# A change to a kernel

A Trainium2 kernel in raw Bass. Each change is traced through the code before it is run; then its result is given, and at the end why.

## The inputs

The reference program's inputs, by name, type and shape:

~~~text
L0_attn_x: float32 [2, 512, 256]
L0_attn_Wq: float32 [2048, 256]
L0_attn_Wk: float32 [2048, 256]
L0_attn_Wv: float32 [2048, 256]
L0_attn_Wo: float32 [256, 2048]
L0_ffn_router_w: float32 [32, 256]
L0_ffn_gate_w: float32 [32, 96, 256]
L0_ffn_up_w: float32 [32, 96, 256]
L0_ffn_down_w: float32 [32, 256, 96]
L1_attn_w_norm: float32 [256]
L1_attn_W_in: float32 [256, 1024]
L1_attn_conv_w: float32 [4, 512]
L1_attn_conv_b: float32 [512]
L1_attn_W_xp: float32 [512, 160]
L1_attn_W_dt: float32 [128, 512]
L1_attn_b_dt: float32 [512]
L1_attn_A_log: float32 [512, 16]
L1_attn_D: float32 [512]
L1_attn_W_out: float32 [512, 256]
L1_ffn_gate_cp: float32 [2033]
L1_ffn_up_cp: float32 [2033]
L1_ffn_down_cp: float32 [2033]
L2_attn_nu_log: float32 [32]
L2_attn_theta_log: float32 [32]
L2_attn_B_re: float32 [32, 256]
L2_attn_B_im: float32 [32, 256]
L2_attn_C_re: float32 [256, 32]
L2_attn_C_im: float32 [256, 32]
L2_attn_D: float32 [256]
L2_ffn_lut: float32 [16]
L2_ffn_gate_idx: int32 [688, 256]
L2_ffn_up_idx: int32 [688, 256]
L2_ffn_down_idx: int32 [256, 688]
L3_attn_w_q: float32 [256, 2048]
L3_attn_b_q: float32 [2048]
L3_attn_w_k: float32 [256, 2048]
L3_attn_b_k: float32 [2048]
L3_attn_w_v: float32 [256, 2048]
L3_attn_b_v: float32 [2048]
L3_attn_w_o: float32 [2048, 256]
L3_attn_b_o: float32 [256]
L3_ffn_router_scale: float32 [256]
L3_ffn_gate_w: float32 [256, 8]
L3_ffn_gate_up: float32 [8, 256, 512]
L3_ffn_down: float32 [8, 256, 256]
L3_ffn_per_expert_scale: float32 [8]
~~~

## The kernel

This version passes the check below. Parts that the changes do not touch are left out, as marked.

~~~python
from contextlib import ExitStack
import numpy as np
import concourse.bass as bass
from concourse import mybir
FP32 = mybir.dt.float32
FP32R = mybir.dt.float32r
BF16 = mybir.dt.bfloat16
INT32 = mybir.dt.int32
ACT = mybir.ActivationFunctionType
ALU = mybir.AluOpType
AXIS = mybir.AxisListType
P = 128
BATCH, T, D = 2, 512, 256
NT = T // P
KD = D // P
HEADS, HD = 16, 128
PAIRS = HEADS // 2
LOOP = 4
QK_SCALE = float(HD) ** -0.5
# ... lines 20 to 25 left out
CH, NS, RANK, TAPS = 512, 16, 128, 4
# ... lines 27 to 40 left out
        self.sem = ctx.enter_context(nc.semaphore(name))
        self.base = 0
    def at(self, n):
        return self.base + n
# ... lines 45 to 57 left out
class Machine:
    def __init__(self, nc, ctx, dram):
# ... lines 60 to 65 left out
        self.xnT_parts_of = [[sb(f"xnT_{part}0", [P, KD, T], FP32R) for part in ("high", "low")], None]
# ... lines 67 to 74 left out
        self.ident = sb("ident", [P, P])
# ... lines 76 to 84 left out
        self.banks = ctx.enter_context(nc.psum_tensor("banks", [P, 6, 512], FP32))
    def hold_parts(self, stage_ctx):
        sb = self.local(stage_ctx)
        self.xnT_parts_of[1] = [sb(f"xnT_{part}1", [P, KD, T], FP32R) for part in ("high", "low")]
# ... lines 89 to 95 left out
    def lend_heads(self):
        high, low = self.xnT_parts_of[1]
        qkT = self.xn[:].rearrange("p t d -> p (t d)").rearrange("p (w c) -> p w c", w=2)
        return [[high[:, i], low[:, i]] for i in range(2)], qkT
# ... lines 100 to 147 left out
        last = nc.tensor.matmul(out, left[a], right[b], start=start and n == 0, stop=stop and n == 2, **kw)
# ... lines 149 to 155 left out
def transition(m, ctx):
# ... lines 157 to 164 left out
    constants = [
        (m.ident[:], dram["ident"]), (m.ident_bf[:], dram["ident_bf"]), (m.mask_bf[:], dram["mask_bf"]),
# ... lines 167 to 177 left out
    def scalar(act):
        act.wait_ge(loaded.sem, loaded.at(16 * len(constants)))
        chain = Chain(act, act_chain)
        nc.scalar.preload_act_table_set("natural_log_exp_and_others")
        chain.all(nc.scalar.activation(lru[:, 0:1], lru_in[:, 0:1], ACT.Abs))
        chain.all(nc.scalar.activation(lru[:, 1:2], lru[:, 0:1], ACT.Exp, scale=-1.0))
# ... lines 184 to 188 left out
        nc.scalar.activation(lru[:, 7:8], lru[:, 6:7], ACT.Exp, scale=-1.0).then_inc(lru_act.sem, 1)
# ... lines 190 to 196 left out
        chain = Chain(dve, lru_chain)
# ... lines 198 to 225 left out
def powers(m, ctx):
# ... lines 227 to 231 left out
    def gpsimd(pool):
        chain = Chain(pool, lru_chain)
        multiply = lambda out, a, b: nc.gpsimd.tensor_tensor(out, a, b, ALU.mult)
# ... lines 235 to 260 left out
        self.loaded, self.chain = m.sig("points_loaded"), m.sig("pool_chain")
# ... lines 262 to 274 left out
        chain = Chain(pool, self.chain)
# ... lines 276 to 299 left out
class RowsBeside:
    def __init__(self, spline, bank):
        self.m, self.rows, self.bank = spline.m, spline.rows, bank
        self.turned, self.stored = self.m.sig("rows_turned"), self.m.sig("turned_stored")
    def tensor(self, pe, n, half):
# ... lines 305 to 307 left out
        for w in ((0, 1), (2,))[half]:
            for k in range(KD):
                at = ((w % 2) * 2 + k) * P
                last = nc.tensor.transpose(m.banks[:, self.bank, at:at + P], self.rows[:, n, w, k * P:(k + 1) * P],
                                           m.ident[:])
        last.then_inc(self.turned.sem, 1)
    def scalar(self, act, n, half):
        nc, m = self.m.nc, self.m
        act.wait_ge(self.turned.sem, self.turned.at(2 * n + half + 1))
# ... lines 317 to 328 left out
    def close(self):
        self.turned.close(16)
        self.stored.close(16)
class TableWeights:
    LINKS = 4 + 4 + 4
    def __init__(self, m, sb, first, lent=None):
        self.m, self.at = m, first
# ... lines 336 to 341 left out
        self.table, self.delta = sb("table", [P, LUT]), sb("delta", [P, LUT // 2])
        self.carrier = sb("carrier", [P, 4])
        self.bits_ready, self.leaves_ready = m.sig("bits_ready"), m.sig("leaves_ready")
        self.loaded, self.chain = m.sig("table_loaded"), m.sig("table_chain")
# ... lines 346 to 350 left out
    def start(self, sp):
        sp.dma_start(self.table[:], self.m.dram["lut"].broadcast_to([P, LUT])).then_inc(self.loaded.sem, 16)
    def first(self, dve):
        dve.wait_ge(self.loaded.sem, self.loaded.at(16))
        low, high = (self.table[:].rearrange("p (j e) -> p e j", e=2)[:, e] for e in range(2))
        self.m.nc.vector.tensor_tensor(self.delta[:], high, low, ALU.subtract).then_inc(self.loaded.sem, 1)
    def part(self, dve, g, par, pair, quarter):
        nc, chain = self.m.nc, Chain(dve, self.chain, self.LINKS * g)
        carry = lambda n: nc.vector.memset(self.carrier[:, n:n + 1], 0.0)
        chain.n = (0, 4, 4, 8)[quarter]
# ... lines 361 to 386 left out
    def leaves_of(self, act, g, half):
# ... lines 388 to 390 left out
        for j in range(4 * half, 4 * half + 4):
            last = nc.scalar.activation(self.leaves[j], self.bits[0], ACT.Identity, scale=self.delta[:, j:j + 1],
                                        bias=self.table[:, 2 * j:2 * j + 1])
        last.then_inc(self.leaves_ready.sem, 1)
    def close(self):
# ... lines 396 to 398 left out
        self.chain.close(GROUPS * self.LINKS)
# ... lines 400 to 409 left out
class Norm:
    def __init__(self, m, b, layer, banks, xn_free=None):
        self.m, self.b, self.layer, self.banks, self.xn_free = m, b, layer, banks, xn_free
# ... lines 413 to 416 left out
        self.turned, self.high_ready, self.low_ready = m.sig("ln_turned"), m.sig("xnT_high"), m.sig("xnT_low")
# ... lines 418 to 423 left out
        self.chain = None
    def stats(self, dve):
        m, nc = self.m, self.m.nc
        self.chain = chain = Chain(dve, self.ln_chain)
# ... lines 428 to 436 left out
        last = nc.vector.tensor_scalar(m.rs[:, 0, 0], variance, 1e-5, None, ALU.add)
# ... lines 438 to 449 left out
    def scale(self, dve):
        m, nc, chain = self.m, self.m.nc, self.chain
        dve.wait_ge(self.stepped.sem, self.stepped.at(1))
        dve.wait_ge(self.rooted.sem, self.rooted.at(1))
        reciprocal_root(nc, chain, self.roots)
        if self.xn_free:
            dve.wait_ge(*self.xn_free)
        for t in range(NT):
            last = nc.vector.tensor_scalar(m.xn[:, t], self.x[:, t], m.mv[:, t, 0:1], m.rs[:, 3, 0, t:t + 1],
                                           ALU.subtract, ALU.mult)
            last.then_inc(self.normed.sem, 1)
        if self.with_rms:
            chain.all(nc.vector.tensor_copy(self.rms[:], m.rs[:, 3, 1]))
    def turn(self, pe, k):
        m, nc = self.m, self.m.nc
        if k and self.banks[0] == self.banks[1]:
            pe.wait_ge(self.high_ready.sem, self.high_ready.at(k))
            if self.split:
                pe.wait_ge(self.low_ready.sem, self.low_ready.at(k))
        for t in range(NT):
            pe.wait_ge(self.normed.sem, self.normed.at(t + 1))
            last = nc.tensor.transpose(m.banks[:, self.banks[k], t * P:(t + 1) * P], m.xn[:, t, k * P:(k + 1) * P],
                                       m.ident[:])
        last.then_inc(self.turned.sem, 1)
    def store(self, act, k):
        nc, bank = self.m.nc, self.m.banks[:, self.banks[k], :]
        act.wait_ge(self.turned.sem, self.turned.at(k + 1))
        last = nc.scalar.activation(self.xnT[:, k], bank, ACT.Copy)
# ... lines 478 to 480 left out
    def low(self, dve, k):
        dve.wait_ge(self.high_ready.sem, self.high_ready.at(k + 1))
        high, low = (part[:, k] for part in self.parts)
        self.m.nc.vector.tensor_tensor(low, self.m.banks[:, self.banks[k], :], high.bitcast(FP32), ALU.subtract)\
          .then_inc(self.low_ready.sem, 1)
    def roots_early(self, dve):
        m, nc, chain = self.m, self.m.nc, self.chain
# ... lines 488 to 494 left out
    def scale_scalar(self, act):
# ... lines 496 to 498 left out
        for t in range(NT):
            m.nc.scalar.activation(m.xn[:, t], self.x[:, t], ACT.Identity, scale=m.rs[:, 3, 0, t:t + 1],
# ... lines 501 to 504 left out
    def scale_again(self, dve):
        dve.wait_ge(self.turned.sem, self.turned.at(KD))
# ... lines 507 to 510 left out
    def scale_again_scalar(self, act):
        act.wait_ge(self.turned.sem, self.turned.at(KD))
        act.wait_ge(self.added.sem, self.added.at(1))
        for t in range(NT):
            xn = self.m.xn[:, t]
            self.m.nc.scalar.activation(xn, xn, ACT.Copy, scale=self.rms[:, t:t + 1]).then_inc(self.scaled.sem, 1)
    def turn_again(self, pe, k):
# ... lines 518 to 522 left out
        for t in range(NT):
            pe.wait_ge(self.scaled.sem, self.scaled.at(t + 1))
            last = m.nc.tensor.transpose(m.banks[:, self.banks[k], t * P:(t + 1) * P],
                                         m.xn[:, t, k * P:(k + 1) * P], m.ident[:])
        last.then_inc(self.turned_again.sem, 1)
    def store_again(self, act, k):
        m = self.m
        act.wait_ge(self.turned_again.sem, self.turned_again.at(k + 1))
        m.nc.scalar.activation(m.xmT[k], m.banks[:, self.banks[k], :], ACT.Copy, scale=m.w_norm[:, k:k + 1])\
         .then_inc(self.stored_again.sem, 1)
    def vector(self, dve, phase):
        if phase == 0:
            self.stats(dve)
        if phase == 2:
            self.scale(dve)
        if phase == 4 and self.split:
            self.low(dve, 0)
        if phase == 6 and self.split:
            self.low(dve, 1)
# ... lines 542 to 554 left out
    def tensor(self, pe, phase):
        one = self.banks[0] == self.banks[1]
        if phase == 3:
            self.turn(pe, 0)
        if phase == (5 if one else 3):
            self.turn(pe, 1)
# ... lines 561 to 564 left out
    def close(self):
        for s, n in ((self.stepped, 1), (self.rooted, 1), (self.normed, NT), (self.turned, KD),
# ... lines 567 to 573 left out
    def stage(self, beside_root):
        def vector(dve):
            self.stats(dve)
            self.scale(dve)
            self.low(dve, 0)
            self.low(dve, 1)
# ... lines 580 to 584 left out
        def tensor(pe):
            self.turn(pe, 0)
            self.turn(pe, 1)
# ... lines 588 to 595 left out
class HeadBuffers:
    def __init__(self, m, layer, ctx, lent=None):
# ... lines 598 to 602 left out
        self.parts = [[sb(f"head_{part}{i}", [P, self.QK + D], FP32R) for part in ("high", "low")] for i in range(2)]
        if lent is None:
            self.values_parts = [[sb(f"values_{part}{i}", [P, self.VALUES], FP32R) for part in ("high", "low")]
# ... lines 606 to 612 left out
    def lend_mlp(self, F, R):
        two = lambda a, cols: [a[:, i * cols:(i + 1) * cols] for i in range(2)]
        turned = lambda a: [b.rearrange("p (r c) -> p r c", c=P) for b in two(a, R * P)]
        return two(self.probs, F), two(self.probsT, F), turned(self.parts[0][0]), turned(self.parts[0][1])
# ... lines 617 to 623 left out
def attention(m, layer, ctx, spline=None, ahead=None, buffers=None, norm_here=False):
# ... lines 625 to 633 left out
    qk_projected, v_projected, scored = m.sig("qk_projected"), m.sig("v_projected"), m.sig("scored")
    turned, attended, added = m.sig("turned"), m.sig("attended"), m.sig("head_added")
    qk_ready, qk_rest_ready, max_ready = m.sig("qk_ready"), m.sig("qk_rest_ready"), m.sig("max_ready")
    exp_ready, probs_ready, v_ready = m.sig("exp_ready"), m.sig("probs_ready"), m.sig("v_ready")
    probsT_ready, y_ready, dve_chain = m.sig("probsT_ready"), m.sig("y_ready"), m.sig("dve_chain")
# ... lines 639 to 662 left out
    halves_until = lambda h, c: h + 3 if not (isinstance(h, int) and h >= HEADS - 2) else HEADS
    def score_tile(i):
        b, at = SCORE_AT[i]
        return m.banks[:, b, at:at + (i + 1) * P]
    def prob_tile(i):
        return probs[:, PROB_AT[i]:PROB_AT[i] + (i + 1) * P]
# ... lines 669 to 719 left out
    def sync(sp):
        def reload(h, c, pair):
# ... lines 722 to 724 left out
            if c % 2 == 0 and not (isinstance(pair, int) and pair + 2 >= PAIRS):
# ... lines 726 to 730 left out
        for h in range(HEADS - LOOP, HEADS - 2):
            reload(h, h % LOOP, h // 2)
        if ahead and ahead.load_first:
            ahead.load_first(sp)
    def tensor(pe):
        def project_qk(par):
            for which in range(2):
                for k in range(KD):
                    at = (which * KD + k) * HD
                    last = exact_product(nc, qk_psum[:, which], [a[:, at:at + HD] for a in parts[par]],
                                         [a[:, k] for a in m.xnT_parts], k == 0, k == KD - 1)
                last.then_inc(qk_projected.sem, 1)
        def project_v(half, par):
            for t in (2 * half, 2 * half + 1):
                out = v_psum[:, (t % 2) * 2 * HD:(t % 2 + 1) * 2 * HD]
                for k in range(KD):
                    last = exact_product(nc, out, [a[:, k, t * P:(t + 1) * P] for a in m.xnT_parts],
                                         [a[:, k * 2 * HD:(k + 1) * 2 * HD] for a in values_parts[par]],
                                         k == 0, k == KD - 1)
            last.then_inc(v_projected.sem, 1)
        def project(h, par):
            pe.wait_ge(qk_split.sem, qk_split.at(h + 1))
            project_qk(par)
        def score():
            for i in (3, 2, 1, 0):
                out = score_tile(i)
                q, key = slice(i * P, (i + 1) * P), slice(0, (i + 1) * P)
                if rotary:
                    nc.tensor.matmul(out, qkT[:, 0, q], qkT[:, 1, key], start=True, stop=False)
                else:
                    exact_product(nc, out, [a[:, 0, q] for a in (qkT, qkT_low)],
                                  [a[:, 1, key] for a in (qkT, qkT_low)], True, False)
                last = nc.tensor.matmul(out[:, i * P:(i + 1) * P], m.ident_bf[:], m.mask_bf[:],
# ... lines 764 to 777 stand in the diff
                                     [a[:, QK:] for a in parts[par]], False, False, skip_group_check=True)
            return last
        def add_head(par):
            add_tiles(par, range(NT)).then_inc(added.sem, 1)
        def attend(h, c):
            columns = slice(c % 2 * HD, (c % 2 + 1) * HD)
            mine = v[c // 2 % 2]
            for k in range(NT):
                if k < 3:
                    pe.wait_ge(probsT_ready.sem, probsT_ready.at(3 * h + k + 1))
                    if not rotary:
                        pe.wait_ge(probsT_low.sem, probsT_low.at(3 * h + k + 1))
                if rotary:
                    last = nc.tensor.matmul(v_psum[:, k * P:T], mine[:, k, columns], turned_tile(k),
                                            start=k == 0, stop=k == NT - 1)
                else:
                    last = exact_product(nc, v_psum[:, k * P:T],
                                         [mine[:, k, columns], v_lows[c // 2 % 2][:, k, columns]],
                                         [turned_tile(k), turned_tile(k, probsT_lows)], k == 0, k == NT - 1)
            last.then_inc(attended.sem, 1)
        def step(h, c, pair):
            first, final = isinstance(h, int) and h == 0, isinstance(h, int) and h == HEADS - 1
            with_values = not (isinstance(h, int) and h >= HEADS - 2)
            par = c % 2
            pe.wait_ge(qk_ready.sem, qk_ready.at(h + 1))
            if rotary:
                pe.wait_ge(qk_rest_ready.sem, qk_rest_ready.at(h + 1))
            if not first:
                pe.wait_ge(probsT_ready.sem, probsT_ready.at(3 * h))
                if not rotary:
                    pe.wait_ge(probsT_low.sem, probsT_low.at(3 * h))
            score()
            if not final:
                project(h + 1, 1 - par)
            elif ahead:
                ahead.route(pe)
            if first:
                pe.wait_ge(v_ready.sem, v_ready.at(2))
                if not rotary:
                    pe.wait_ge(v_low.sem, v_low.at(2))
            else:
                pe.wait_ge(y_ready.sem, y_ready.at(h))
                pe.wait_ge(y_low.sem, y_low.at(h))
            if with_values:
                pe.wait_ge(values_split.sem, values_split.at(pair + 2))
                project_v(par, (c // 2 + 1) % 2)
# ... lines 824 to 831 stand in the diff
            if not rotary:
                pe.wait_ge(v_low.sem, v_low.at(halves_until(h, c)))
            attend(h, c)
        pe.sem_inc(added.sem, 1)
        if norm_here:
            wait_xnT(m, pe)
        project(0, 0)
        pe.wait_ge(values_split.sem, values_split.at(1))
        project_v(0, 0)
        if rotary:
            clear_acc(m, pe)
        else:
            pe.wait_ge(rope_loaded.sem, rope_loaded.at(32))
            for h in range(2):
                nc.tensor.matmul(m.acc[:, h, :], one_row[:], bo_row[:].unsqueeze(1).broadcast_to([1, 2, D]),
                                 start=True, stop=False, skip_group_check=True)
        pe.wait_ge(v_ready.sem, v_ready.at(1))
        if not rotary:
            pe.wait_ge(v_low.sem, v_low.at(1))
        project_v(1, 0)
        step(0, 0, 0)
        with pe.Fori(0, HEADS // LOOP - 1) as i:
            for c in range(1, LOOP + 1):
                step(LOOP * i + c, c % LOOP, 2 * i + c // 2)
        for h in range(HEADS - LOOP + 1, HEADS):
            step(h, h % LOOP, h // 2)
        pe.wait_ge(y_ready.sem, y_ready.at(HEADS))
        pe.wait_ge(y_low.sem, y_low.at(HEADS))
        pe.wait_ge(wo_split.sem, wo_split.at(HEADS))
        add_head(1)
    def vector(dve):
        def low_of_qk(h, which):
            dve.wait_ge(qk_high.sem, qk_high.at(2 * h + which + 1))
# ... lines 865 to 867 left out
        def low_of_turned(h, k):
            at, cols = TURNED_BANKS[k]
            dve.wait_ge(probsT_ready.sem, probsT_ready.at(3 * h + k + 1))
            nc.vector.tensor_tensor(probsT_lows[:, at:at + cols], m.banks[:, k, 0:cols],
                                    probsT[:, at:at + cols].bitcast(FP32), ALU.subtract)\
              .then_inc(probsT_low.sem, 1)
        def turn(h, which, chain):
            dve.wait_ge(qk_projected.sem, qk_projected.at(2 * h + which + 1))
            for to, of in ((0, 32), (32, 0)):
                chain.link(nc.vector.tensor_tensor(rot[to:to + 32, which], qk_psum[of:of + 32, which],
                                                   rope_sin[of:of + 32], ALU.mult))
        def turn_rest(h, chain):
            turn(h, 1, chain)
            cos = rope_cos[:].unsqueeze(1).broadcast_to([64, 2, T])
            chain.wait()
            chain.link(nc.vector.tensor_tensor(qk_psum[0:64], qk_psum[0:64], cos, ALU.mult))
            chain.wait()
            nc.vector.tensor_tensor(qkT[0:64], rot[:], qk_psum[0:64], ALU.add).then_inc(qk_ready.sem, 1)
        def spread_v(n, half, par):
            if not rotary:
                dve.wait_ge(v_ready.sem, v_ready.at(n + 1))
                pair_of = lambda a: a[:, 2 * half:2 * half + 2].rearrange("p t c -> p (t c)")
                nc.vector.tensor_tensor(pair_of(v_lows[par]), v_psum, pair_of(v[par]).bitcast(FP32), ALU.subtract)\
                  .then_inc(v_low.sem, 1)
        def softmax(h, chain, next_turned=False):
            def negate(tiles):
                chain.wait()
                nc.vector.tensor_scalar(neg_max[:, tiles], row_max[:, tiles], -QK_SCALE, None, ALU.mult)\
                  .then_inc(max_ready.sem, 1)
            def scale(n, tiles):
                dve.wait_ge(exp_ready.sem, exp_ready.at(2 * h + n + 1))
                chain.all(nc.vector.reciprocal(row_inv[:, tiles], row_sum[:, tiles]))
                for i in (tiles.stop - 1, tiles.start):
                    last = nc.vector.tensor_scalar(prob_tile(i), prob_tile(i), row_inv[:, i:i + 1], None, ALU.mult)
                return last
            for n, i in enumerate((3, 2, 1, 0)):
                if n < 3:
                    dve.wait_ge(scored.sem, scored.at(3 * h + n + 1))
# ... lines 906 to 912 stand in the diff
        def store_low(h):
            dve.wait_ge(y_ready.sem, y_ready.at(h + 1))
            if rotary:
                last = nc.vector.scalar_tensor_tensor(yT_low[:], v_psum, 1.0 / 3.0, yT[:].bitcast(FP32),
                                                      ALU.mult, ALU.subtract)
            else:
                last = nc.vector.scalar_tensor_tensor(yT_low[:], v_psum, bias_of(h, 2), yT[:].bitcast(FP32),
                                                      ALU.add, ALU.subtract)
            last.then_inc(y_low.sem, 1)
        per = CHAIN_QK + CHAIN_SOFTMAX
        def head(h, c):
            at = CHAIN_QK + per * h
            chain = Chain(dve, dve_chain, at)
            softmax(h, chain, rotary)
            if rotary:
                turn_rest(h + 1, chain)
                store_low(h)
                return
            if not (isinstance(h, int) and h >= HEADS - 2):
                spread_v(h + 2, c % 2, (c // 2 + 1) % 2)
            low_of_qk(h + 1, 0)
            low_of_turned(h, 0)
            low_of_qk(h + 1, 1).then_inc(qk_ready.sem, 1)
            low_of_turned(h, 1)
            low_of_turned(h, 2)
            store_low(h)
        if rotary:
            dve.wait_ge(rope_loaded.sem, rope_loaded.at(32))
            chain = Chain(dve, dve_chain)
            turn(0, 0, chain)
            turn_rest(0, chain)
        else:
            dve.wait_ge(bias_loaded.sem, bias_loaded.at(16))
# ... lines 946 to 953 left out
                head(LOOP * i + c, c)
        for h in range(HEADS - LOOP, HEADS - 1):
            head(h, h % LOOP)
        softmax(HEADS - 1, Chain(dve, dve_chain, CHAIN_QK + per * (HEADS - 1)))
        if ahead:
            ahead.choose(dve)
        if not rotary:
            for k in range(len(TURNED_BANKS)):
                low_of_turned(HEADS - 1, k)
        store_low(HEADS - 1)
        if ahead and ahead.weigh:
            ahead.weigh(dve)
    def scalar(act):
        def spread_rest(h):
            if rotary:
                act.wait_ge(qk_projected.sem, qk_projected.at(2 * h + 2))
                nc.scalar.activation(qkT[64:P], qk_psum[64:P], ACT.Copy).then_inc(qk_rest_ready.sem, 1)
            else:
                for which in range(2):
                    act.wait_ge(qk_projected.sem, qk_projected.at(2 * h + which + 1))
                    nc.scalar.activation(qkT[:, which], qk_psum[:, which], ACT.Identity,
                                         bias=bias_of(h, which)).then_inc(qk_high.sem, 1)
        def store_v(n, half, par):
            act.wait_ge(v_projected.sem, v_projected.at(n + 1))
            out = v[par][:, 2 * half:2 * half + 2].rearrange("p t c -> p (t c)")
            nc.scalar.activation(out, v_psum, ACT.Copy).then_inc(v_ready.sem, 1)
        def exponentials(h):
            for n, i in enumerate((3, 2, 1, 0)):
                if n < 3:
                    act.wait_ge(max_ready.sem, max_ready.at(3 * h + n + 1))
                last = nc.scalar.activation(prob_tile(i), score_tile(i), ACT.Exp, bias=neg_max[:, i:i + 1],
                                            scale=QK_SCALE, accum_out=row_sum[:, i:i + 1])
                if i in (2, 0):
# ... lines 987 to 993 stand in the diff
            act.wait_ge(attended.sem, attended.at(h + 1))
            if rotary:
                nc.scalar.activation(yT[:], v_psum, ACT.Copy, scale=1.0 / 3.0).then_inc(y_ready.sem, 1)
            else:
                nc.scalar.activation(yT[:], v_psum, ACT.Identity, bias=bias_of(h, 2)).then_inc(y_ready.sem, 1)
        def high_wo(h, par):
            act.wait_ge(added.sem, added.at(h))
            nc.scalar.activation(parts[par][0][:, QK:], raw[par][:, QK:], ACT.Copy).then_inc(wo_high.sem, 1)
        def head(h, c, turn_of):
            par = c % 2
            last_heads = isinstance(h, int) and h >= HEADS - 2
            exponentials(h)
            spread_rest(h + 1)
            if not last_heads:
                store_v(h + 2, par, (c // 2 + 1) % 2)
            store_turned(h)
            if not last_heads:
                high_qk(act, par, 2 * turn_of + c // 2 + 2)
                if par == 0 and not (isinstance(h, int) and h >= HEADS - 4):
                    high_values(act, c // 2 % 2, turn_of + 2)
            store_y(h)
            high_wo(h + 1, 1 - par)
        if not rotary:
            act.wait_ge(bias_loaded.sem, bias_loaded.at(16))
        spread_rest(0)
        store_v(0, 0, 0)
        store_v(1, 1, 0)
        with act.Fori(0, HEADS // LOOP - 1) as i:
            for c in range(LOOP):
                head(LOOP * i + c, c, i)
        for h in range(HEADS - LOOP, HEADS - 1):
            head(h, h % LOOP, h // LOOP)
        if ahead:
            ahead.first_high(act)
        exponentials(HEADS - 1)
        if ahead and ahead.second_high:
            ahead.second_high(act)
        store_turned(HEADS - 1)
        store_y(HEADS - 1)
        if ahead and ahead.exponent:
            ahead.exponent(act)
    def gpsimd(pool):
        def lows(h, c, pair):
            low_qk(pool, h + 2, c % 2)
            if c % 2 == 0 and not (isinstance(pair, int) and pair + 2 >= PAIRS):
                low_values(pool, pair + 2, c // 2 % 2)
            low_wo(pool, h + 1, 1 - c % 2)
        if spline:
            spline.make(pool, lambda h: lows(h, h % LOOP, h // 2) if h < HEADS - 2 else None)
        else:
            with pool.Fori(0, HEADS // LOOP - 1) as i:
                for c in range(LOOP):
                    lows(LOOP * i + c, c, 2 * i + c // 2)
            for h in range(HEADS - LOOP, HEADS - 2):
# ... lines 1048 to 1059 stand in the diff
            s.close(HEADS)
        for s in (values_high, values_split):
            s.close(PAIRS)
        rope_loaded.close(32)
        if rotary:
            qk_rest_ready.close(HEADS)
        else:
            bias_loaded.close(16)
            qk_high.close(2 * HEADS)
            v_low.close(HEADS)
            probsT_low.close(3 * HEADS)
        for s in loaded:
            s.close(16 * HEADS // 2)
        for s in values_loaded:
            s.close(16 * PAIRS // 2)
    return (Stage(sync=first_sync, scalar=first_scalar, gpsimd=first_gpsimd),
            Stage(close, sync, tensor, vector, scalar, gpsimd))
def head_rows(dram, h):
    return dram[bass.ds(h, 1)].rearrange("a p f -> (a p) f")
class Hidden:
    def __init__(self, groups, cols, rows, experts, act):
        self.groups, self.cols, self.rows, self.experts, self.act = groups, cols, rows, experts, act
        self.one_bank = 2 * cols <= 512
class MlpSteps:
    def __init__(self, multiply, turn, add, activate, store_turned, store_low, gate, close, act_out, hidden):
        self.multiply, self.turn, self.add, self.activate = multiply, turn, add, activate
        self.store_turned, self.store_low, self.gate, self.close = store_turned, store_low, gate, close
        self.act_out, self.hidden = act_out, hidden
def gated_mlp_engines(m, shape, sb, first_bank, gate_up, down, scale_of, split, turned_banks=2, lent=None):
    nc = m.nc
    gate_done, gated, hidden_ready = m.sig("gate_up_done"), m.sig("gated"), m.sig("hidden_ready")
    hidden_turned, hiddenT_ready, added = m.sig("hidden_turned"), m.sig("hiddenT_ready"), m.sig("group_added")
    F, R = shape.cols, len(shape.rows)
# ... lines 1093 to 1109 left out
    def multiply(t, par, gpar):
        gate, up, both = gate_up_psum(par)
        if split:
            outs = [both] if both is not None else [gate, up]
            for w, out in enumerate(outs):
                for k in range(KD):
                    left = [part[:, k, t * P:(t + 1) * P] for part in m.xnT_parts]
                    right = [part if both is not None else part[:, w] for part in gate_up(gpar, k)]
# ... lines 1118 to 1120 left out
        if both is not None:
            for k in range(KD):
                last = nc.tensor.matmul(both, m.xnT[:, k, t * P:(t + 1) * P], gate_up(gpar, k),
                                        start=k == 0, stop=k == KD - 1)
        else:
            for w, out in enumerate((gate, up)):
                for k in range(KD):
                    last = nc.tensor.matmul(out, m.xnT[:, k, t * P:(t + 1) * P], gate_up(gpar, k)[:, w],
                                            start=k == 0, stop=k == KD - 1)
        last.then_inc(gate_done.sem, 1)
    def turn(pe, n, par, bank=None):
        bank = par if bank is None else bank
        pe.wait_ge(hidden_ready.sem, hidden_ready.at(n + 1))
        if turned_banks == 1 and not (isinstance(n, int) and n == 0):
            pe.wait_ge(hiddenT_ready.sem, hiddenT_ready.at(n))
            pe.wait_ge(low_ready.sem, low_ready.at(n))
        for r, rows in enumerate(shape.rows):
            last = nc.tensor.transpose(turned_psum(bank)[0:rows, r], hidden[par][:, r * P:r * P + rows], m.ident[:])
        last.then_inc(hidden_turned.sem, 1)
    def add(pe, n, t, par, gpar):
        pe.wait_ge(hiddenT_ready.sem, hiddenT_ready.at(n + 1))
        if split:
            pe.wait_ge(low_ready.sem, low_ready.at(n + 1))
            for r, rows in enumerate(shape.rows):
                left = [hiddenT[par][0:rows, r], hiddenT_low[par][0:rows, r]]
                last = exact_product(nc, m.acc_tile(t), left, [part[0:rows] for part in down(gpar, r)],
# ... lines 1147 to 1149 left out
        for r, rows in enumerate(shape.rows):
            last = nc.tensor.matmul(m.acc_tile(t), hiddenT[par][0:rows, r], down(gpar, r)[0:rows],
# ... lines 1152 to 1156 left out
    def store_turned(act, n, par, bank=None):
        bank = par if bank is None else bank
        act.wait_ge(hidden_turned.sem, hidden_turned.at(n + 1))
        whole = sum(r == P for r in shape.rows)
        last = nc.scalar.activation(hiddenT[par][:, 0:whole], turned_psum(bank)[:, 0:whole], ACT.Copy)
# ... lines 1162 to 1165 left out
    def store_low(dve, n, par):
        dve.wait_ge(hiddenT_ready.sem, hiddenT_ready.at(n + 1))
        whole = sum(r == P for r in shape.rows)
        for rows, r in [(P, slice(0, whole))] + [(rows, slice(whole, R)) for rows in shape.rows[whole:]]:
# ... lines 1170 to 1172 left out
    def gate(dve, n, g, t, par):
# ... lines 1174 to 1177 left out
        else:
            cols = F // shape.experts
            for e in range(shape.experts):
                at = slice(e * cols, (e + 1) * cols)
# ... lines 1182 to 1190 left out
    return MlpSteps(multiply, turn, add, activate, store_turned, store_low, gate, close, act_out, hidden)
# ... lines 1192 to 1197 left out
class MixtureStart:
    def __init__(self, m, layer, sb):
# ... lines 1200 to 1202 left out
        F, R = (F0, 3) if layer == 0 else (F3, 2)
        self.GU, self.WIDTH = KD * 2 * F, KD * 2 * F + R * D
        self.n_loads = 1 if layer == 0 else 3
        self.raw = sb("experts0", [P, self.WIDTH])
        self.parts = [sb(f"experts_{part}0", [P, self.WIDTH], FP32R) for part in ("high", "low")]
# ... lines 1208 to 1217 left out
        self.gu_high, self.gu_split, self.down_high, self.down_split = (
            m.sig("gu_high"), m.sig("gu_split"), m.sig("down_high"), m.sig("down_split"))
# ... lines 1220 to 1222 left out
        self.chain = None
# ... lines 1224 to 1248 left out
        self.chain = chain = Chain(dve, self.dve_chain)
# ... lines 1250 to 1257 left out
        m, nc, chain, E, TOP = self.m, self.m.nc, self.chain, self.E, self.TOP
# ... lines 1259 to 1281 left out
        nc, chain, chosen, expd, sums, weight = (self.m.nc, self.chain, self.chosen, self.expd, self.sums, self.weight)
# ... lines 1283 to 1297 left out
    def first_high(self, act):
        nc, GU = self.m.nc, self.GU
        act.wait_ge(self.experts_loaded[0].sem, self.experts_loaded[0].at(16))
        nc.scalar.activation(self.parts[0][:, 0:GU], self.raw[:, 0:GU], ACT.Copy).then_inc(self.gu_high.sem, 1)
        nc.scalar.activation(self.parts[0][:, GU:], self.raw[:, GU:], ACT.Copy).then_inc(self.down_high.sem, 1)
    def low_first(self, pool):
        nc, GU = self.m.nc, self.GU
        for columns, high, split in ((slice(0, GU), self.gu_high, self.gu_split),
                                     (slice(GU, self.WIDTH), self.down_high, self.down_split)):
# ... lines 1307 to 1309 left out
def mixture(m, layer, ctx, table_at=None, buffers=None, rows=None, norm=None, start=None):
    nc = m.nc
    shape = Hidden(GROUPS, F0, (P, P, P), 4, ACT.Silu) if layer == 0 else Hidden(GROUPS, F3, (P, P), 1, ACT.Gelu)
    F, R = shape.cols, len(shape.rows)
    experts_dram = m.dram[f"experts{layer}"]
    ITEMS = NT * GROUPS
    UNROLL = 2 * NT
# ... lines 1317 to 1322 left out
    GU, weight = start.GU, start.weight
    experts_loaded, gu_high, gu_split, down_high, down_split, logits_in = (
        start.experts_loaded, start.gu_high, start.gu_split, start.down_high, start.down_split, start.logits_in)
    raw = [start.raw, sb("experts1", [P, start.WIDTH])]
    parts = [start.parts, [sb(f"experts_{part}1", [P, start.WIDTH], FP32R) for part in ("high", "low")]]
    gu = [[a[:, 0:GU].rearrange("p (k w f) -> p k w f", k=KD, w=2) for a in pair] for pair in parts]
    dn = [[a[:, GU:].rearrange("p (r d) -> p r d", d=D) for a in pair] for pair in parts]
    scale_of = lambda g, t, e: weight[:, t, bass.ds(g * shape.experts + e, 1)]
    mlp = gated_mlp_engines(
        m, shape, sb, 0, lambda gpar, k: [a[:, k] for a in gu[gpar]], lambda gpar, r: [a[:, r] for a in dn[gpar]],
        scale_of, True, turned_banks=1 if norm else 2, lent=buffers.lend_mlp(F, R) if table_at and merged else None)
    multiply, turn, add = mlp.multiply, mlp.turn, mlp.add
    activate, store_turned, store_low, gate = mlp.activate, mlp.store_turned, mlp.store_low, mlp.gate
    added = m.sig("group_added")
    table = None
    if table_at is not None:
        table = TableWeights(m, sb, table_at, buffers.lend_table() if merged else None)
    row_slot = lambda n: n - (ITEMS - 2 * UNROLL + 1) if isinstance(n, int) else -1
    norm_phase = lambda n: n - (ITEMS - norm.phases + 1) if isinstance(n, int) else -1
    def sync(sp):
        def load(g, gpar):
            sp.dma_start(raw[gpar][:], head_rows(experts_dram, g)).then_inc(experts_loaded[gpar].sem, 16)
        if not merged and not started:
            start.load_router(sp)
        if table and not started:
            table.start(sp)
        if table and started:
            table.start(sp)
            table.load(sp, 0, 0)
# ... lines 1352 to 1355 left out
        if table and not started:
            table.load(sp, 0, 0)
        if table:
            table.load(sp, 1, 1)
        with sp.Fori(0, GROUPS // 2 - 1) as i:
            for gpar in range(2):
                g = 2 * i + gpar
                sp.wait_ge(gu_split.sem, gu_split.at(g + 1))
                sp.wait_ge(down_split.sem, down_split.at(g + 1))
                load(g + 2, gpar)
                if table:
                    sp.wait_ge(table.read.sem, table.read.at(g + 1))
                    table.load(sp, g + 2, gpar)
    def tensor(pe):
# ... lines 1370 to 1372 left out
        def step(n, c, pair):
            if c < UNROLL:
                gpar, t, nxt = c // NT, c % NT, (c + 1) % UNROLL
            if n is not None and not (isinstance(n, int) and n == ITEMS - 1):
                if nxt % NT == 0:
                    pe.wait_ge(gu_split.sem, gu_split.at(2 * pair + (3 if nxt == 0 else 2)))
# ... lines 1379 to 1381 left out
            turn(pe, n, c % 2)
            if not (isinstance(n, int) and n == 0):
# ... lines 1384 to 1391 left out
        pe.wait_ge(gu_split.sem, gu_split.at(1))
# ... lines 1393 to 1403 left out
    def vector(dve):
# ... lines 1405 to 1409 left out
        if table and not started:
            table.first(dve)
        def step(n, c, pair):
            nxt, nxt_pair = (c + 1) % UNROLL, pair + (c + 1) // UNROLL
            if not (isinstance(n, int) and n == ITEMS - 1):
                gate(dve, n + 1, 2 * nxt_pair + nxt // NT, nxt % NT, nxt % 2)
            store_low(dve, n, c % 2)
            if table:
                table.part(dve, 2 * pair + c // NT, c // NT, pair, c % NT)
# ... lines 1419 to 1421 left out
        if table and started:
            table.first(dve)
# ... lines 1424 to 1431 left out
    def high_gu(act, g, gpar, use):
        act.wait_ge(experts_loaded[gpar].sem, experts_loaded[gpar].at(use))
        nc.scalar.activation(parts[gpar][0][:, 0:GU], raw[gpar][:, 0:GU], ACT.Copy)\
          .then_inc(gu_high.sem, 1)
    def high_down(act, g, gpar):
        if not (isinstance(g, int) and g < 2):
            act.wait_ge(added.sem, added.at(NT * (g - 1) + 1))
        nc.scalar.activation(parts[gpar][0][:, GU:], raw[gpar][:, GU:], ACT.Copy)\
# ... lines 1440 to 1442 left out
    def scalar(act):
        def step_act(n, c, pair, final=False):
# ... lines 1445 to 1449 left out
            if table and c % NT in (1, 2):
                table.leaves_of(act, 2 * pair + c // NT, c % NT - 1)
            if rows and 0 <= row_slot(n) < UNROLL:
                rows.scalar(act, row_slot(n), 1)
            if norm and norm_phase(n) >= 0:
                norm.scalar(act, norm_phase(n))
            if c == 0 and started:
                high_gu(act, 2 * pair + 1, 1, 16 * (pair + 1))
            if c == 1:
                high_down(act, 2 * pair + 1, 1)
            if not final:
                if c == 3:
                    high_gu(act, 2 * pair + 2, 0, 16 * (pair + 2))
                if c == 5:
                    high_down(act, 2 * pair + 2, 0)
                if c == 7 and not started:
                    high_gu(act, 2 * pair + 3, 1, 16 * (pair + 2))
        if not merged and not started:
            start.first_high(act)
            second_high(act)
        if not started:
            start.exponent(act)
        activate(act, 0, 0)
        with act.Fori(0, LOOPS) as i:
            for c in range(UNROLL):
                step_act(UNROLL * i + c, c, i)
        for n in range(ITEMS - TAIL, ITEMS):
            step_act(n, n % UNROLL, n // UNROLL, final=n >= ITEMS - UNROLL)
        if norm:
            norm.scalar(act, norm.phases - 1)
    def gpsimd(pool):
        def low(columns, high, split, g, gpar):
            pool.wait_ge(high.sem, high.at(g + 1))
# ... lines 1483 to 1489 stand in the diff
        low_gu(1, 1)
        with pool.Fori(0, GROUPS // 2 - 1) as i:
            low_down(2 * i + 1, 1)
            low_gu(2 * i + 2, 0)
            low_down(2 * i + 2, 0)
            low_gu(2 * i + 3, 1)
        low_down(GROUPS - 1, 1)
        if norm and norm.with_xm:
            norm.add_input(pool)
    def close():
        mlp.close()
        added.close(1)
        if table:
            table.close()
        if rows:
            rows.close()
        if norm:
            norm.close()
        start.loaded.close(16 * start.n_loads)
        for s in (start.routed, logits_in, start.exp_in):
            s.close(1)
        if layer == 3:
            start.scaled_router.close(1)
        for s in experts_loaded:
            s.close(16 * GROUPS // 2)
        for s in (gu_high, gu_split, down_high, down_split):
            s.close(GROUPS)
    ahead = Ahead(start.load_router, start.route, start.begin_vector, start.choose, start.first_high, second_high)
    return Stage(close, sync, tensor, vector, scalar, gpsimd), ahead, (added, ITEMS + 1)
def state_space(m, b, ctx, norm, load_in):
    nc, dram = m.nc, m.dram
    in_loaded, vec_loaded, xp_loaded, loaded = (m.sig("ss_in_loaded"), m.sig("ss_vec_loaded"), m.sig("ss_xp_loaded"),
                                                m.sig("ss_loaded"))
# ... lines 1523 to 1546 left out
    TURN_GAP = {7: 5, 9: 5, 11: 5, 13: 5} if norm.with_xm else {7: 6, 10: 6}
# ... lines 1548 to 1593 left out
    bank = lambda i: m.banks[:, i, :]
# ... lines 1595 to 1621 left out
    def tensor(pe):
# ... lines 1623 to 1642 left out
        def multiply(i):
            f, half = i // 2, slice(i % 2 * HALF, (i % 2 + 1) * HALF)
# ... lines 1645 to 1690 left out
        for step in range(STEPS):
# ... lines 1692 to 1695 left out
            nc.tensor.matmul(y_psum(c), m.ident[:], product[:, step % PRODUCTS], start=n == 0, stop=n == NS - 1)\
# ... lines 1697 to 1705 left out
            if step in NORM_TURN:
                norm.turn(pe, NORM_TURN[step])
            if step in XM_TURN:
                norm.turn_again(pe, XM_TURN[step])
            if step in MULTIPLY_AT:
# ... lines 1711 to 1715 left out
                if item - 1 in TURN_GAP:
                    turn = sorted(TURN_GAP).index(item - 1)
                    if turn >= KD:
                        pe.wait_ge(norm.stored_again.sem, norm.stored_again.at(turn - KD + 1))
                    else:
                        pe.wait_ge(norm.high_ready.sem, norm.high_ready.at(turn + 1))
                        if norm.split:
                            pe.wait_ge(norm.low_ready.sem, norm.low_ready.at(turn + 1))
# ... lines 1724 to 1729 left out
    def scalar(act):
        def take_x(c):
            act.wait_ge(x_projected.sem, x_projected.at(c + 1))
            nc.scalar.activation(conv[:, c], x_psum(c), ACT.Identity, scale=vec[:, c, TAPS - 1:TAPS],
# ... lines 1734 to 1742 left out
        def exp_dt(c, step):
            act.wait_ge(softplus_step.sem, softplus_step.at(step))
            nc.scalar.activation(du[:, c], du[:, c], ACT.Exp, scale=-1.0).then_inc(softplus_step.sem, 1)
# ... lines 1746 to 1764 left out
        def take_z(c):
            act.wait_ge(z_projected.sem, z_projected.at(c + 1))
            nc.scalar.activation(silu_z[:, c], z_psum(c), ACT.Copy, scale=0.5).then_inc(z_taken.sem, 1)
# ... lines 1768 to 1773 left out
        for step in range(STEPS):
# ... lines 1775 to 1781 left out
            nc.scalar.activation(state_psum(step), delta[:, c], ACT.Exp, scale=A[:, c, n:n + 1])\
              .then_inc(decay_ready.sem, 1)
            if step in TANH_AT:
# ... lines 1785 to 1788 left out
                nc.scalar.activation(half_gate[:], gate_psum, ACT.Copy, scale=0.5).then_inc(half_taken.sem, 1)
                nc.scalar.activation(hidden[item % 2][:], gate_psum, ACT.Tanh, scale=0.5).then_inc(gate_bent.sem, 1)
# ... lines 1791 to 1826 left out
    def vector(dve):
        chain = Chain(dve, dve_chain)
# ... lines 1829 to 1874 left out
        for step in range(STEPS):
# ... lines 1876 to 1891 left out
            if step in NORM_LOW:
                norm.low(dve, NORM_LOW[step])
# ... lines 1894 to 1896 left out
    def gpsimd(pool):
# ... lines 1898 to 1910 left out
        nc.gpsimd.tensor_tensor(skip, m.ident[:].unsqueeze(1).broadcast_to([P, KC, P]),
# ... lines 1912 to 1970 left out
def linear_recurrence(m, b, ctx, parts, norm, split_here):
# ... lines 1972 to 1980 left out
    GU = KD * 2 * INTER2
    pieces = [(0, GU // 2), (GU // 2, GU), (GU, LUT_COLS)]
# ... lines 1983 to 1985 left out
    gu_w = [a[:, 0:GU].rearrange("p (g k w f) -> p g k w f", g=2, k=KD, w=2) for a in parts]
    down_w = [a[:, GU:].rearrange("p (r d) -> p r d", d=D) for a in parts]
# ... lines 1988 to 1990 left out
    multiply, turn, add = mlp.multiply, mlp.turn, mlp.add
# ... lines 1992 to 2000 left out
    def tensor(pe):
# ... lines 2002 to 2015 left out
        for n in range(ITEMS):
# ... lines 2017 to 2024 left out
            turn(pe, n, n % 2)
# ... lines 2026 to 2058 left out
    def scalar(act):
        def high(piece):
            at = slice(*pieces[piece])
# ... lines 2062 to 2073 left out
    def gpsimd(pool):
        for n, piece in enumerate((0, 2, 1) if split_here else ()):
            at = slice(*pieces[piece])
# ... lines 2077 to 2117 left out
def projection_ahead(m):
    turned, loaded = m.sig("qk_ready"), m.sig("ss_in_loaded")
    def sync(sp):
        sp.wait_ge(turned.sem, turned.at(HEADS))
# ... lines 2122 to 2129 left out
def hybrid_stack_kernel(nc, dram, out):
    with ExitStack() as ctx:
# ... lines 2132 to 2163 left out
        with ExitStack() as late_ctx:
            m.hold_parts(late_ctx)
            with ExitStack() as parts_ctx:
                parts = [parts_ctx.enter_context(nc.sbuf_tensor(f"lut_{part}", [P, LUT_COLS], FP32R))
                         for part in ("high", "low")]
# ... lines 2169 to 2180 left out
def shape_constants():
    f32, bf16 = np.float32, np.dtype("bfloat16")
    out = {"ident": np.eye(P, dtype=f32), "ident_bf": np.eye(P).astype(bf16)}
# ... lines 2184 to 2195 left out
    base, frac, at = spline_grid()
# ... lines 2197 to 2212 left out
    at = i - 1 - base[:, None]
# ... lines 2214 to 2220 left out
def laid_out(v):
# ... lines 2222 to 2238 left out
        both = np.stack([gate, up], 1).reshape(KD, P, 2, GROUPS, -1)
# ... lines 2240 to 2255 left out
    rank, low, high = np.split(v["L1_attn_W_xp"], (RANK, RANK + NS), axis=1)
    out["w_xp"] = by_rows(np.concatenate([np.stack([low, high], 2).reshape(CH, -1), rank], 1))
# ... lines 2258 to 2293 left out
~~~

## The check

Each version is built for the chip and then run in the instruction-level simulator with its race detector on. The run must end, and the outputs must be finite and agree with the reference within bounds. A version can fail by a data race, a semaphore race, a deadlock, NaN or inf, wrong values, a read of memory that it has not written, or a refusal by the build. The simulator fills memory that was never written with NaN and refuses most reads of bytes that still belong to an earlier tile.

## Change 1, to the kernel above

~~~diff
--- before.py
+++ after.py
@@ -764,14 +764,19 @@
                                         start=False, stop=True)
                 if i != 1:
                     last.then_inc(scored.sem, 1)
-        def turn():
-            for k in range(NT):
-                out = score_tile(3 - k)
-                for i in range(k, NT):
-                    last = nc.tensor.transpose(out[:, (i - k) * P:(i - k + 1) * P],
-                                               prob_tile(i)[:, k * P:(k + 1) * P], m.ident[:])
-                if k != 2:
-                    last.then_inc(turned.sem, 1)
+        def turn_block(i, k):
+            return nc.tensor.transpose(score_tile(3 - k)[:, (i - k) * P:(i - k + 1) * P],
+                                       prob_tile(i)[:, k * P:(k + 1) * P], m.ident[:])
+        def turn(h):
+            pe.wait_ge(exp_ready.sem, exp_ready.at(2 * h + 2))
+            pe.wait_ge(probs_ready.sem, probs_ready.at(2 * h + 1))
+            for i in (3, 2):
+                for k in range(i + 1):
+                    turn_block(i, k)
+            pe.wait_ge(probs_ready.sem, probs_ready.at(2 * h + 2))
+            turn_block(1, 0)
+            turn_block(0, 0).then_inc(turned.sem, 1)
+            turn_block(1, 1).then_inc(turned.sem, 1)
         def add_tiles(par, tiles):
             for t in tiles:
                 last = exact_product(nc, m.acc_tile(t), [a[:, t * P:(t + 1) * P] for a in (yT, yT_low)],
@@ -824,8 +829,7 @@
             if not first:
                 pe.wait_ge(wo_split.sem, wo_split.at(h))
                 add_tiles(1 - par, (0, 1))
-            pe.wait_ge(probs_ready.sem, probs_ready.at(h + 1))
-            turn()
+            turn(h)
             if not first:
                 add_tiles(1 - par, (2, 3)).then_inc(added.sem, 1)
             pe.wait_ge(v_ready.sem, v_ready.at(halves_until(h, c)))
@@ -906,7 +910,7 @@
                 chain.link(nc.vector.reduce_max(row_max[:, i:i + 1], score_tile(i), AXIS.X))
                 if i != 1:
                     negate(slice(i, i + 1) if i else slice(0, 2))
-            scale(0, slice(2, 4))
+            scale(0, slice(2, 4)).then_inc(probs_ready.sem, 1)
             if next_turned:
                 turn(h + 1, 0, chain)
             scale(1, slice(0, 2)).then_inc(probs_ready.sem, 1)
@@ -987,7 +991,8 @@
                     last.then_inc(exp_ready.sem, 1)
         def store_turned(h):
             for k, (at, cols) in enumerate(TURNED_BANKS):
-                act.wait_ge(turned.sem, turned.at(3 * h + k + 1))
+                if k < 2:
+                    act.wait_ge(turned.sem, turned.at(2 * h + k + 1))
                 nc.scalar.activation(probsT[:, at:at + cols], m.banks[:, k, 0:cols], ACT.Copy)\
                   .then_inc(probsT_ready.sem, 1)
         def store_y(h):
@@ -1048,12 +1053,12 @@
                 lows(h, h % LOOP, h // 2)
         low_wo(pool, HEADS - 1, 1)
         if ahead and ahead.low_first:
-            pool.wait_ge(probs_ready.sem, probs_ready.at(HEADS))
+            pool.wait_ge(probs_ready.sem, probs_ready.at(2 * HEADS))
             ahead.low_first(pool)
     def close():
-        for s, n in ((qk_projected, 2 * HEADS), (v_projected, HEADS), (scored, 3 * HEADS), (turned, 3 * HEADS),
+        for s, n in ((qk_projected, 2 * HEADS), (v_projected, HEADS), (scored, 3 * HEADS), (turned, 2 * HEADS),
                      (attended, HEADS), (added, HEADS + 1), (qk_ready, HEADS), (max_ready, 3 * HEADS), (exp_ready, 2 * HEADS),
-                     (probs_ready, HEADS), (v_ready, HEADS), (probsT_ready, 3 * HEADS), (y_ready, HEADS),
+                     (probs_ready, 2 * HEADS), (v_ready, HEADS), (probsT_ready, 3 * HEADS), (y_ready, HEADS),
                      (dve_chain, HEADS * (CHAIN_QK + CHAIN_SOFTMAX))):
             s.close(n)
         for s in (qk_split_high, qk_split, wo_high, wo_split, y_low):
@@ -1483,7 +1488,10 @@
             nc.gpsimd.tensor_tensor(parts[gpar][1][:, columns], raw[gpar][:, columns],
                                     parts[gpar][0][:, columns].bitcast(FP32), ALU.subtract)\
               .then_inc(split.sem, 1)
-        low_gu = lambda g, gpar: low(slice(0, GU), gu_high, gu_split, g, gpar)
+        def low_gu(g, gpar):
+            if table and not (isinstance(g, int) and g < 2):
+                pool.wait_ge(table.chain.sem, table.chain.at(table.LINKS * (g - 1) + 4))
+            low(slice(0, GU), gu_high, gu_split, g, gpar)
         low_down = lambda g, gpar: low(slice(GU, GU + R * D), down_high, down_split, g, gpar)
         if not started:
             start.low_first(pool)
~~~

### Trace

1. The hunks, in order.
   - PE `turn()` becomes `turn_block(i, k)` and `turn(h)`. The loop goes by row tile `i`, with waits on `exp_ready` and `probs_ready`, and two increments of `turned` per head instead of three. It touches the score banks and `probs`.
   - `step` drops its own wait on `probs_ready.at(h + 1)` and calls `turn(h)`.
   - DVE `scale(0, slice(2, 4))` now increments `probs_ready`.
   - ACT `store_turned` waits on `turned` only for k of 0 and 1, at `2 * h + k + 1`.
   - Pool waits for `probs_ready.at(2 * HEADS)`, and the `close` counts become `2 * HEADS`.
   - Pool `low_gu` in the mixture gets a wait on `table.chain`.

2. Coverage of the transposed blocks. The old loop made (i, k) for k=0..3 and i=k..3, ten blocks. The new one makes (3,0),(3,1),(3,2),(3,3),(2,0),(2,1),(2,2), then (1,0),(0,0),(1,1), also ten. Destinations:
   - Score tile 3 gets (3,0) at 384:512, (2,0) at 256:384, (1,0) at 128:256 and (0,0) at 0:128.
   - Tile 2 gets (3,1), (2,1) and (1,1), at 256, 128 and 0.
   - Tile 1 gets (3,2) at 128 and (2,2) at 0.
   - Tile 0 gets (3,3).

   The formula `score_tile(3 - k)[:, (i - k) * P:...]` is the old one, so each block lands where it did.

3. Which bank is complete at which count? `store_turned` reads `m.banks[:, k, 0:cols]` for three entries of `TURNED_BANKS`. `SCORE_AT` and `TURNED_BANKS` are left out. The old increments at k=0, 1 and 3 show that the first read needed column 0, the second column 1, and the third columns 2 and 3 together. In the new order column 0 ends with (0,0), which carries the first `turned`. Column 1 ends with (1,1), which carries the second. Columns 2 and 3 end with (2,2) and (3,3), both before (1,1). The TensorE page of the Trainium skill states that MATMULs start and complete in program order, so `turned` at 2h+2 means all three are done. ACT's third read has no wait of its own but follows the second wait in ACT's queue. Closed.

4. Could ACT read a bank that PE still writes? After `turned` = 2h+1 ACT copies column 0's bank. PE has only (1,1) left, which goes to column 1's tile. The three reads are of separate banks 0, 1 and 2, so (1,1) is in bank 1 while ACT is in bank 0. ACT enters bank 1 only at 2h+2. PE's next write to these banks is `score()` of h+1, behind `pe.wait_ge(probsT_ready.sem, probsT_ready.at(3 * h))` with the next h, which is after the third copy. In the version without rotary the `probsT_low` wait covers DVE's reads.

5. Can the early transposes overwrite scores still in use? For h=0, (3,0) writes tile 3 and (3,2), (3,3) write tiles 1 and 0 before the second half of the softmax has been scaled. `pe.wait_ge(exp_ready.sem, exp_ready.at(2 * h + 2))` stands first. ACT increments `exp_ready` at i=2 and i=0, so value 2 at h=0 means that all four exponentials have read their tiles. DVE's `reduce_max` reads precede that: the exponential for i=1 waits for `max_ready.at(3 * h + 3)`, from `negate(slice(0, 2))` after `chain.wait()`. Later DVE work (`scale`, `turn(h + 1, 0, chain)`) reads `probs` and `qk_psum`, not the score tiles. That `exp_ready` wait is needed, since `probs_ready` 2h+1 depends only on the first `exp_ready`. It is there.

6. Are the sources of the early blocks finished? `scale(0, slice(2, 4))` scales tile 3, then tile 2, and returns the instruction for tile 2, whose increment gives 2h+1. The DVE queue is strict FIFO, and the old single increment likewise sat on the last of a run. Tiles 1 and 0 come from `scale(1, ...)`, increment 2h+2, awaited before (1,0). While PE reads tiles 3 and 2, DVE writes tiles 1 and 0 at other `PROB_AT` columns. For h=0 the waits are 1 and 2; h=7: 15 and 16; h=15: 31 and 32. `prob_tile(i)` is overwritten by the exponentials of h+1, which wait through `max_ready` and `scored` for PE's later `score()`. No overlap.

7. PSUM written bits with the interleaved banks. Each transpose is a complete write; nothing accumulates in tiles 0 to 3 between `score()` and `attend`. A transpose that clears the bits of its bank clears no data. The `add_tiles` groups are in `m.acc`, outside these banks. The next `score()` begins with `start=True`. Values are unaffected.

8. Any cycle in attention? PE before `turn(h)` has issued `score()` and `project(h + 1, ...)`. DVE between the two scales waits in `turn(h + 1, 0, chain)` for `qk_projected` 2(h+1)+1, which `project` gives. ACT reaches `exponentials(h)` after `high_wo(h, ...)`, which waits for `added.at(h)`: 1 from `pe.sem_inc`, then one per `add_tiles(..., (2, 3))`. For h=1, `added.at(1)` is already met. At h=2 it needs 2, given in step(1) after `turn(1)`, and head 1's exponentials come before that on ACT. For h=15, `ahead.route` sits in the same place as before. No cycle.

9. Counts. `turned`: 2 per head, 32, closed at `2 * HEADS`. `probs_ready`: 2 per head, 32, and Pool waits for 32, the last increment. `softmax(HEADS - 1, ...)` runs both scales as well. The printed lines show no other wait on either signal in this stage; left-out lines could only matter if they held one. Each is incremented from one engine, in order.

10. Pool's new wait: can it be met? `LINKS` = 12 and `chain.n = (0, 4, 4, 8)[quarter]`, so the count reaches 12(g-1)+4 by the end of quarter 0, or at the latest before quarter 2, of group g-1. For g=2 it is 16, for g=3 it is 28. DVE does that part in step n = 4(g-1), after `gate` of item n+1 and `store_low` of n, both in group g-1. For g=2 these are items 4 and 5, needing `gu_split` 2, from `low_gu(1, 1)`, which skips the wait, and `low_down(1, 1)`, issued before it on Pool. Group g is needed only when PE multiplies item 4g, in step 4g-1.

11. Does quarter 0 of g-1 depend on Pool being past `low_gu(g)` some other way? Its table load is issued by SP at trip g-3 of `load(g + 2)`, behind `gu_split.at(g - 2)` and `down_split.at(g - 2)`: Pool work of group g-3. ACT's `high_down(g - 1)` waits for `added` of group g-3, which needs only earlier splits. Lines 361 to 386 of `part` are left out, but ACT's `leaves_of` for g-1 runs in ACT's own group g-1 steps, before anything of group g. The last trip, g = GROUPS-1, waits on group GROUPS-2; the rest follows. No cycle.

12. Is the new wait well formed? `self.chain = m.sig("table_chain")` has `.sem` and `.at`; `Chain` wraps it locally in `part` only, so `table.chain` is still the signal. `isinstance(g, int) and g < 2` is false for `2 * i + 2`; `NT * (g - 1) + 1` already uses such an expression. With `table` None the wait falls away. A delay only moves Pool's write of `parts[gpar][1]` later; its readers hold for `gu_split`. SP's reload also holds for it.

13. Weighing. No unordered access, unmet count or missing write appears. The riskiest new access is the transposes into score tiles 1 and 0 before the second scale; `pe.wait_ge(exp_ready.sem, exp_ready.at(2 * h + 2))` closes it. Second is the copy of bank 2 without its own wait, closed by PE's order and the wait at 2h+2. What remains open is the left-out lines, those of `part` and `Chain` among them. The forecast is a pass.

Verdict before the run: it passes the check (chance of passing: 89 in 100).

### Result

The version passed the check. It also gave the right result on a Trainium2 chip.

## Why change 1 passed

A near version failed with a data race:

~~~text
PsumBankConflict: PSUM bank conflict (core 0): PE WRITE(banks) and the earlier Activation READ(banks) both use PSUM bank 4, partitions 0-31, and nothing orders them: the earlier instruction is Activation instruction #27 and engine PE is only synchronized with Activation instructions through #25.
Prior Instruction I-1432 : ACT Activation out=[dt.float32@probs_6_set+1152:[[1280, 128], [1, 128]], dt.float32@row_sum_6_set:[[4, 128], [1, 1]]] in=[dt.float32@banks_set+1280:[[3072, 128], [1, 128]], dt.float32@neg_max_6_set:[[4, 128], [1, 1]], 0.08838834764831845, 0] func=ActivationFunctionType.Exp  update:S[exp_ready]++1
[cut]
~~~

From that version to this one:

~~~diff
--- before.py
+++ after.py
@@ -769,4 +769,5 @@
                                        prob_tile(i)[:, k * P:(k + 1) * P], m.ident[:])
         def turn(h):
+            pe.wait_ge(exp_ready.sem, exp_ready.at(2 * h + 2))
             pe.wait_ge(probs_ready.sem, probs_ready.at(2 * h + 1))
             for i in (3, 2):
~~~

The easiest place to break is the start of `turn(h)`: (3,2), (2,2) and (3,3) overwrite score tiles 1 and 0 before the second `scale`. `probs_ready.at(2 * h + 1)` does not cover this, because `scale(0, slice(2, 4))` follows only `exp_ready.at(2 * h + 1)`, raised after tile 2's exponential. The line `pe.wait_ge(exp_ready.sem, exp_ready.at(2 * h + 2))` does: value 2h+2 comes with i=0, the last exponential.

The near version lacks only that line. Its message names a PE write against Activation #27, an `Exp` that reads 128 columns of `banks`, so score tile 0 (i=0). PE is synchronized only through #25; in the order 3, 2, 1, 0 that is tile 2's exponential, the one `probs_ready` stands on.

The read starts at `banks+1280`, which is index 2, column 256 if counted in elements, and its bank is printed as bank 4. The PE instruction is not printed; (3,2) is likely, as the first block into tile 1, if tiles 1 and 0 share that bank (`SCORE_AT` is left out). The rule is the message's unordered-bank check; the Trainium skill's PSUM page likewise asks for semaphore guards by bank × quadrant.

The trace in hindsight. The forecast was right. Step 5 decided it: it found that `probs_ready` 2h+1 follows only the first `exp_ready`, and named the added wait as needed. The near version's conflict confirms that exact line.

Recounted: ten blocks, waits 1 and 2, 15 and 16, 31 and 32, and `table.chain` 16 and 28 all hold. One clause of step 11 is false: ACT's `leaves_of` for g-1 does not run before anything of group g. For example, `high_gu(act, 2 * pair + 2, 0, 16 * (pair + 2))` stands at c == 3, ahead of the leaves of group 2 * pair + 1 at c of 5 and 6. The conclusion survives, because that `high_gu` waits only for `experts_loaded`, and SP's load of group g waits for the splits of group g-2, not for Pool's `low_gu(g)`.

Steps 3 and 4 inferred the bank contents with `SCORE_AT` and `TURNED_BANKS` left out; steps 9 to 11 rested partly on left-out waits and the unseen body of `part`. The simulator pass settles these for the checker, and the right result on the chip agrees.

To carry over. When a PE overwrite of PSUM score tiles is moved ahead of the full softmax, check that its wait covers the last exponential reading each bank it writes, not just the readiness of its source tiles.
